# Output stores moved from plain DMAs on the sync queue to indirect scatter DMAs issued by GpSimd, addressed through an on-chip table of row numbers

A Trainium2 kernel in raw Bass, reviewed for correctness before it was run.

## The reference

~~~python
import numpy as np
import jax
import jax.numpy as jnp
def _softmax(x, axis=-1):
    return jax.nn.softmax(x, axis=axis)
def _gelu(x):
    return jax.nn.gelu(x, approximate=True)
def _silu(x):
    return jax.nn.silu(x)
def _sigmoid(x):
    return jax.nn.sigmoid(x)
def _layernorm(x, axis=-1, eps=1e-05):
    m = jnp.mean(x, axis=axis, keepdims=True)
    v = jnp.var(x, axis=axis, keepdims=True)
    return (x - m) / jnp.sqrt(v + eps)
def _scatter_add(tgt, idx, src, axis=0):
    return tgt.at[idx].add(src)
def _segment_sum(src, seg, n):
    return jax.ops.segment_sum(src, seg, n)
kernel_name = 'mk_vit_tower_d1_tok_img256_r4_34f72c'
def setup_inputs(seed: int=0):
    np.random.seed(seed)
    _w = jnp.asarray
    def _rec_inputs():
        import jax
        import jax.numpy as jnp
        _rk = jax.random.key(seed)
        x = -0.000392918 + 0.999932 * jax.random.normal(jax.random.fold_in(_rk, 1), (16, 1, 128, 512), jnp.float32)
        return x
    x = _rec_inputs()
    def _L0_tok_setup():
        import jax, jax.numpy as jnp
        import numpy as np
        PATCH = 8
        EMBED = 64
        N_MELS = 128
        N_FRAMES = 512
        BATCH = 64
        NUM_PATCHES = N_MELS // PATCH * (N_FRAMES // PATCH)
        key = jax.random.key(seed)
        k1, k2, k3, k4 = jax.random.split(key, 4)
        x = jax.random.normal(k1, (BATCH, 1, N_MELS, N_FRAMES), dtype=jnp.float32)
        W = jax.random.normal(k2, (EMBED, PATCH * PATCH), dtype=jnp.float32) * (1.0 / np.sqrt(PATCH * PATCH))
        b = jax.random.normal(k3, (EMBED,), dtype=jnp.float32) * 0.01
        pos_embed = jax.random.normal(k4, (1, NUM_PATCHES, EMBED), dtype=jnp.float32) * 0.02
        return {'x': x, 'W': W, 'b': b, 'pos_embed': pos_embed}
    _L0_tok_all = _L0_tok_setup()
    _L0_tok_in = {k: v for k, v in _L0_tok_all.items() if k in ('W', 'b', 'pos_embed')}
    del _L0_tok_all
    def _L0_attn_setup():
        import jax, jax.numpy as jnp
        import numpy as np
        IN_C = 64
        KEY_C = 64
        VAL_C = 64
        HEADS = 8
        key = jax.random.key(seed)
        ks = jax.random.split(key, 9)
        s = 0.02
        return {'x': jax.random.normal(ks[0], (4, 2048, IN_C), dtype=jnp.float32), 'Wk': jax.random.normal(ks[1], (KEY_C, IN_C), dtype=jnp.float32) * s, 'bk': jax.random.normal(ks[2], (KEY_C,), dtype=jnp.float32) * s, 'Wq': jax.random.normal(ks[3], (KEY_C, IN_C), dtype=jnp.float32) * s, 'bq': jax.random.normal(ks[4], (KEY_C,), dtype=jnp.float32) * s, 'Wv': jax.random.normal(ks[5], (VAL_C, IN_C), dtype=jnp.float32) * s, 'bv': jax.random.normal(ks[6], (VAL_C,), dtype=jnp.float32) * s, 'Wr': jax.random.normal(ks[7], (IN_C, VAL_C), dtype=jnp.float32) * s, 'br': jax.random.normal(ks[8], (IN_C,), dtype=jnp.float32) * s}
    _L0_attn_all = _L0_attn_setup()
    _L0_attn_in = {k: v for k, v in _L0_attn_all.items() if k in ('Wk', 'bk', 'Wq', 'bq', 'Wv', 'bv', 'Wr', 'br')}
    del _L0_attn_all
    def _L0_ffn_setup():
        import jax, jax.numpy as jnp
        import numpy as np
        D_MODEL = 64
        N_EXPERTS = 16
        HIDDEN = 128
        SCALE = 0.02
        key = jax.random.key(seed)
        ks = jax.random.split(key, 5)
        x = jax.random.normal(ks[0], (4, 2048, D_MODEL), dtype=jnp.float32)
        gate_w = jax.random.normal(ks[1], (D_MODEL, N_EXPERTS), dtype=jnp.float32) * SCALE
        gate_b = jnp.zeros((N_EXPERTS,), dtype=jnp.float32)
        w1 = jax.random.normal(ks[2], (N_EXPERTS, D_MODEL, HIDDEN), dtype=jnp.float32) * SCALE
        w2 = jax.random.normal(ks[3], (N_EXPERTS, D_MODEL, HIDDEN), dtype=jnp.float32) * SCALE
        w3 = jax.random.normal(ks[4], (N_EXPERTS, HIDDEN, D_MODEL), dtype=jnp.float32) * SCALE
        return {'x': x, 'gate_w': gate_w, 'gate_b': gate_b, 'w1': w1, 'w2': w2, 'w3': w3}
    _L0_ffn_all = _L0_ffn_setup()
    _L0_ffn_in = {k: v for k, v in _L0_ffn_all.items() if k in ('gate_w', 'gate_b', 'w1', 'w2', 'w3')}
    del _L0_ffn_all
    return {'x': x, 'L0_tok_W': _L0_tok_in['W'], 'L0_tok_b': _L0_tok_in['b'], 'L0_tok_pos_embed': _L0_tok_in['pos_embed'], 'L0_attn_Wk': _L0_attn_in['Wk'], 'L0_attn_bk': _L0_attn_in['bk'], 'L0_attn_Wq': _L0_attn_in['Wq'], 'L0_attn_bq': _L0_attn_in['bq'], 'L0_attn_Wv': _L0_attn_in['Wv'], 'L0_attn_bv': _L0_attn_in['bv'], 'L0_attn_Wr': _L0_attn_in['Wr'], 'L0_attn_br': _L0_attn_in['br'], 'L0_ffn_gate_w': _L0_ffn_in['gate_w'], 'L0_ffn_gate_b': _L0_ffn_in['gate_b'], 'L0_ffn_w1': _L0_ffn_in['w1'], 'L0_ffn_w2': _L0_ffn_in['w2'], 'L0_ffn_w3': _L0_ffn_in['w3']}
def reference(x, L0_tok_W, L0_tok_b, L0_tok_pos_embed, L0_attn_Wk, L0_attn_bk, L0_attn_Wq, L0_attn_bq, L0_attn_Wv, L0_attn_bv, L0_attn_Wr, L0_attn_br, L0_ffn_gate_w, L0_ffn_gate_b, L0_ffn_w1, L0_ffn_w2, L0_ffn_w3):
    import jax
    import jax.numpy as jnp
    def _L0_tok_ref(x, W, b, pos_embed):
        import jax, jax.numpy as jnp
        import numpy as np
        PATCH = 8
        EMBED = 64
        N_MELS = 128
        N_FRAMES = 512
        BATCH = 64
        NUM_PATCHES = N_MELS // PATCH * (N_FRAMES // PATCH)
        B = x.shape[0]
        mp, fp = (N_MELS // PATCH, N_FRAMES // PATCH)
        xs = x[:, 0]
        patches = xs.reshape(B, mp, PATCH, fp, PATCH).transpose(0, 1, 3, 2, 4).reshape(B, mp * fp, PATCH * PATCH)
        emb = jnp.einsum('bnk,ek->bne', patches, W) + b
        return emb + pos_embed
    def _L0_attn_ref(x, Wk, bk, Wq, bq, Wv, bv, Wr, br):
        import jax, jax.numpy as jnp
        import numpy as np
        IN_C = 64
        KEY_C = 64
        VAL_C = 64
        HEADS = 8
        n, N, c = x.shape
        xi = x.reshape(n, c, N)
        K = jnp.einsum('oc,ncs->nos', Wk, xi) + bk[None, :, None]
        Q = jnp.einsum('oc,ncs->nos', Wq, xi) + bq[None, :, None]
        V = jnp.einsum('oc,ncs->nos', Wv, xi) + bv[None, :, None]
        dk = KEY_C // HEADS
        dv = VAL_C // HEADS
        Kh = K.reshape(n, HEADS, dk, N)
        Qh = Q.reshape(n, HEADS, dk, N)
        Vh = V.reshape(n, HEADS, dv, N)
        Kh = jax.nn.softmax(Kh, axis=3)
        Qh = jax.nn.softmax(Qh, axis=2)
        ctx = jnp.einsum('nhks,nhvs->nhkv', Kh, Vh)
        att = jnp.einsum('nhkv,nhks->nhvs', ctx, Qh)
        agg = att.reshape(n, VAL_C, N)
        rep = jnp.einsum('ov,nvs->nos', Wr, agg) + br[None, :, None]
        out = rep + xi
        return jnp.transpose(out, (0, 2, 1))
    def _L0_ffn_ref(x, gate_w, gate_b, w1, w2, w3):
        import jax, jax.numpy as jnp
        import numpy as np
        D_MODEL = 64
        N_EXPERTS = 16
        HIDDEN = 128
        SCALE = 0.02
        n_experts = w1.shape[0]
        logits = jnp.einsum('bsd,de->bse', x, gate_w) + gate_b
        probs = jax.nn.softmax(logits, axis=-1)
        top_probs, top_idx = jax.lax.top_k(probs, 2)
        top_probs = top_probs / jnp.sum(top_probs, axis=-1, keepdims=True)
        dispatch = jnp.sum(jax.nn.one_hot(top_idx, n_experts, dtype=x.dtype) * top_probs[..., None], axis=-2)
        h1 = jnp.einsum('bsd,edh->bseh', x, w1)
        h2 = jnp.einsum('bsd,edh->bseh', x, w2)
        hidden = jax.nn.silu(h1) * h2
        expert_out = jnp.einsum('bseh,eho->bseo', hidden, w3)
        return jnp.einsum('bseo,bse->bso', expert_out, dispatch)
    h = _L0_tok_ref(x, L0_tok_W, L0_tok_b, L0_tok_pos_embed)
    h = h + _L0_attn_ref(_layernorm(h, axis=-1), L0_attn_Wk, L0_attn_bk, L0_attn_Wq, L0_attn_bq, L0_attn_Wv, L0_attn_bv, L0_attn_Wr, L0_attn_br)
    h = h + _L0_ffn_ref(_layernorm(h, axis=-1), L0_ffn_gate_w, L0_ffn_gate_b, L0_ffn_w1, L0_ffn_w2, L0_ffn_w3)
    return h
_drawn_inputs = setup_inputs
def setup_inputs(seed=0):
    import zlib
    import numpy as np
    out = dict(_drawn_inputs(seed))
    spreads = {'L0_ffn_gate_b': (0.0, 0.8)}
    factors = {'L0_tok_b': 6.007,
     'L0_tok_pos_embed': 2.849,
     'L0_attn_Wk': 8.0,
     'L0_attn_bk': 8.0,
     'L0_attn_Wq': 8.0,
     'L0_attn_bq': 8.0,
     'L0_attn_Wv': 8.0,
     'L0_attn_bv': 8.0,
     'L0_attn_Wr': 8.0,
     'L0_attn_br': 4.265,
     'L0_ffn_gate_w': 8.0,
     'L0_ffn_w1': 8.0,
     'L0_ffn_w2': 8.0,
     'L0_ffn_w3': 8.0}
    for name, (base, spread) in spreads.items():
        noise = np.random.default_rng([zlib.crc32(name.encode()), seed]).standard_normal(out[name].shape)
        drawn = base * np.exp(spread * noise) if base else spread * noise
        out[name] = jnp.asarray(drawn.astype(out[name].dtype))
    for name, factor in factors.items():
        out[name] = (out[name] * factor).astype(out[name].dtype)
    return out
~~~

## The kernel before

This version passed the check below.

Parts that the change does not touch are left out, as marked.

~~~python
from contextlib import ExitStack
import concourse.bass as bass
from concourse import mybir
F32 = mybir.dt.float32
F32R = mybir.dt.float32r
U32 = mybir.dt.uint32
ACT = mybir.ActivationFunctionType
ALU = mybir.AluOpType
AX_X = mybir.AxisListType.X
P = 128
IMAGES, MELS, FRAMES = 16, 128, 512
PATCH = 8
E = 64
MP, FP = MELS // PATCH, FRAMES // PATCH
TOKENS = MP * FP
ROWS = TOKENS // E
HEAD = 8
EXPERTS, HIDDEN = 16, 128
EPS = 1e-5
PAIRS = IMAGES // 2
BLOCKS = TOKENS // P
CHUNK = 512
TILES = CHUNK // P
CHUNKS = 2 * TOKENS // CHUNK
SLOTS = CHUNKS * EXPERTS
EPAIRS = EXPERTS // 2
SHIFTED = FRAMES - PATCH + 1
SILUS, HIDS, GATED = 4, 4, 4
EARLY = 2
EMBED, ADD1, ADD_BIAS = 0, (0, 1), (26, 27)
MEAN1, CENTER1, SQUARE1, VAR1, SCALE1 = (7, 9), (8, 9), (9, 11), (10, 12), (10, 11)
QKV = tuple(range(14, 22))
QKV_OUT = QKV
KPART, KTURN, KMAX, KSPREAD, KSUB = (19, 23), 26, 25, 27, (28, 29)
QMAX, QCENTER = (20, 25), (23, 24)
EXPS, KSUM, CONTEXT, CMASK, MIX, MSCALE = 31, 32, 33, 33, 35, 36
QSUM, QSCALE, QTURN = (33, 34), (33, 35), (38, 39)
ATTENDED, ADD2 = (40, 42), (40, 42)
MEAN2, CENTER2, SQUARE2, VAR2, SCALE2 = (41, 42), (41, 44), (42, 47), (45, 47), (46, 49)
ROUTE = {1: 0, 2: 16, 3: 33, 0: 51}
Z_TURN, Z_HI, Z_LO, LOGITS, LOGITS_OUT = 0, 0, 0, 3, 3
TOP, SHARES, GATES, GATES_TURN, GATES_OUT = 4, 5, 6, 8, 8
FOLD = {0: 5, 1: 5, 2: 7, 3: 12}
FINISH = {0: 5, 1: 5, 2: 7, 3: 11}
def vit_kernel(nc, x, tok_w, tok_b, pos, wk, bk, wq, bq, wv, bv, wr, br, gate_w, gate_b, w1, w2, w3, out):
    embed_dram = nc.dram_tensor("embed_scratch", (2, TOKENS, E), F32, kind="Internal").ap()
    gates_dram = nc.dram_tensor("gates_scratch", (2, EXPERTS, CHUNK), F32, kind="Internal").ap()
    with ExitStack() as ctx:
        def sb(name, shape, dt=F32):
            return ctx.enter_context(nc.sbuf_tensor(name, shape, dt))
        def bank(name):
            return ctx.enter_context(nc.psum_tensor(name, [P, 512], F32))
        def sem(name):
            return ctx.enter_context(nc.semaphore(name))
# ... lines 55 to 78 left out
        emb = sb("emb", [P, BLOCKS, 2, E])
        hx = sb("hx", [P, TOKENS])
        squares = sb("squares", [P, TOKENS])
        stats = [[sb(f"stats{n}_{k}", [P, 2 * BLOCKS]) for k in range(5)] for n in range(2)]
        qkv = sb("qkv", [P, BLOCKS, 3 * P])
# ... lines 84 to 92 left out
        mix = sb("mix", [P, P])
        qsT = sb("qsT", [P, TOKENS])
        h2 = sb("h2", [P, BLOCKS, 2, E])
        z = sb("z", [P, BLOCKS, 2, E])
        zs = [sb(f"zs{n}", [P, CHUNK], F32R) for n in range(CHUNKS)]
        residual = [sb(f"residual{n}", [P, TILES, E]) for n in range(CHUNKS)]
        logits_lo = sb("logits_lo", [P, TILES, EXPERTS])
        logits = sb("logits", [P, TILES, EXPERTS])
        top = sb("top", [P, TILES, 8])
        top_id = sb("top_id", [P, TILES, 8], U32)
        margin = sb("margin", [P, TILES])
        half_tanh = sb("half_tanh", [P, TILES])
        share = [sb(f"share{n}", [P, TILES]) for n in range(2)]
        hot = [sb(f"hot{n}", [P, TILES, EXPERTS]) for n in range(2)]
        weighted = [sb(f"weighted{n}", [P, TILES, EXPERTS]) for n in range(2)]
        gates = sb("gates", [P, TILES, EXPERTS])
        gatesT = sb("gatesT", [TILES * EXPERTS, P])
        gate_rows = [sb(f"gate_rows{n}", [P, EPAIRS, CHUNK]) for n in range(2)]
        silu = [sb(f"silu{n}", [P, CHUNK]) for n in range(SILUS)]
        hid = [sb(f"hid{n}", [P, CHUNK]) for n in range(HIDS)]
        gated = [sb(f"gated{n}", [P, CHUNK]) for n in range(GATED)]
        acc = [sb(f"acc{n}", [P, CHUNK]) for n in range(2)]
        result = [sb(f"result{n}", [P, TILES, E]) for n in range(2)]
        h1_ps = [bank(f"h1_ps{n}") for n in range(2)]
        h2_ps = [bank(f"h2_ps{n}") for n in range(2)]
        y_ps = bank("y_ps")
        tail_ps = bank("tail_ps")
        att_ps = [bank(f"att_ps{n}") for n in range(2)]
        passed = sem("passed")
        tok_w_loaded = sem("tok_w_loaded")
        embed_in = sem("embed_in")
        small_in = sem("small_in")
        experts_in = sem("experts_in")
        pool_const = sem("pool_const")
        setup_perm = sem("setup_perm")
        setup_turned = sem("setup_turned")
        setup_zero = sem("setup_zero")
        setup_done = sem("setup_done")
        positions_ready = sem("positions_ready")
        split_hi = sem("split_hi")
        experts_hi = sem("experts_hi")
# ... lines 134 to 186 left out
        shares_ready = sem("shares_ready")
        hot_ready = sem("hot_ready")
        weighted_ready = sem("weighted_ready")
        gates_ready = sem("gates_ready")
        gates_turned = sem("gates_turned")
        gatesT_ready = sem("gatesT_ready")
        gates_stored = sem("gates_stored")
        early_rows_in = [sem(f"early_rows_in{n}") for n in range(2)]
        gate_rows_in = [sem(f"gate_rows_in{n}") for n in range(2)]
        h1_done = sem("h1_done")
        h2_done = sem("h2_done")
        silu_done = sem("silu_done")
        hid_done = sem("hid_done")
        y_done = sem("y_done")
        gated_done = sem("gated_done")
        acc_done = sem("acc_done")
        folded = sem("folded")
        result_ready = sem("result_ready")
        result_out = [sem(f"result_out{n}") for n in range(2)]
        EMBED_DMAS = 1 + 1
        SMALL_DMAS = 8 + 1 + 6 + 2 + 1
        block = ctx.enter_context(nc.Block())
        def reuse(eng, last_use, count):
            if not isinstance(count, int) or count > 0:
                eng.wait_ge(last_use, count)
        def lone_wait(eng, signal, count):
            eng.wait_ge(signal, count)
            eng.sem_inc(passed, 1)
        def before(m, c):
            return (m, c - 1) if c else (m - 1, CHUNKS - 1)
        def projected(m, k):
            c, e = divmod(k, EXPERTS)
            if e % 2 == 0:
                return None
            if e >= 3:
                return m, c, (e - 3) // 2
            started = c > 0 or not isinstance(m, int) or m > 0
            return (*before(m, c), EPAIRS - 1) if started else None
        def place(c):
            t0 = c % (CHUNKS // 2) * TILES
            return c // (CHUNKS // 2), slice(t0, t0 + TILES)
        def split(m, c):
            return CHUNKS * m + (1, 3, 2, 4)[c]
        def uses(m, c):
            return CHUNKS // 2 * m + c // 2 + 1
        def for_slots(eng, attend, experts):
            for k in range(SLOTS):
                attend(0, k)
            for k in range(SLOTS):
                experts(0, k)
                attend(1, k)
            with eng.Fori(1, PAIRS - 1) as m:
                for k in range(SLOTS):
                    experts(m, k)
                    attend(m + 1, k)
            for k in range(SLOTS):
                experts(PAIRS - 1, k)
        def for_routes(m, k, route):
            for c in range(1, CHUNKS):
# ... lines 246 to 248 left out
        def _(sp):
            def load_rows(m):
                for b in range(2):
                    for i in range(PATCH):
                        row = x[2 * m + b, 0, i, :]
                        src = bass.AP(tensor=row.tensor, offset=row.offset,
                                      ap=[[1, PATCH], [PATCH * FRAMES, MP], [1, SHIFTED]])
                        p0 = b * E + i * PATCH
                        sp.dma_start(rows[p0:p0 + PATCH, :, 0:SHIFTED], src).then_inc(rows_in, 16)
            def spread_gates(m, c):
                n, ring = CHUNKS * m + c, c % 2
                lone_wait(sp, gatesT_ready, n + 1)
                sp.dma_start(gates_dram[ring].rearrange("e (t s) -> t e s", s=P),
                             gatesT[:, :]).then_inc(gates_stored, 16)
                lone_wait(sp, gates_stored, 16 * (n + 1))
                if not isinstance(n, int) or n > 1:
                    lone_wait(sp, gated_done, EPAIRS * (n - 1))
                for qs, rows_loaded in ((slice(0, EARLY), early_rows_in), (slice(EARLY, EPAIRS), gate_rows_in)):
                    for half in range(2):
                        src = gates_dram[ring].rearrange("(q a) t -> a q t", a=2)[half, qs]
                        sp.dma_start(gate_rows[ring][half * E:(half + 1) * E, qs, :],
                                     src.partition_broadcast(E)).then_inc(rows_loaded[ring], 16)
            def store(m, c):
                b, blocks = place(c)
                lone_wait(sp, result_ready, CHUNKS * m + c + 1)
                dst = out[2 * m + b, blocks.start * P:blocks.stop * P, :].rearrange("(t s) e -> s t e", s=P)
                sp.dma_start(dst, result[c % 2][:, :, :]).then_inc(result_out[c % 2], 16)
            def store_embedding(m):
                if not isinstance(m, int) or m > 0:
                    lone_wait(sp, attended, 2 * m)
                for u in range(2):
                    lone_wait(sp, emb_ready, 4 * m + 2 * u + 2)
                    for b in range(2):
                        dst = embed_dram[b, u * CHUNK:(u + 1) * CHUNK, :].rearrange("(t s) e -> s t e", s=P)
                        sp.dma_start(dst, emb[:, u * TILES:(u + 1) * TILES, b, :]).then_inc(emb_stored, 16)
            def load_channels(m):
                lone_wait(sp, emb_stored, 64 * (m + 1))
                for b in range(2):
                    sp.dma_start(hx[b * E:(b + 1) * E, :],
                                 embed_dram[b].rearrange("(c r) e -> c (r e)", r=ROWS)).then_inc(hx_in, 16)
            def pair(m, first, rows_left, pairs_left):
                if pairs_left:
                    store_embedding(m + 1)
                    load_channels(m + 1)
                if not first:
                    store(m - 1, 3)
                spread_gates(m, 1)
                if rows_left:
                    load_rows(m + 2)
                store(m, 0)
                spread_gates(m, 2)
                store(m, 1)
                spread_gates(m, 3)
                if pairs_left:
                    spread_gates(m + 1, 0)
                store(m, 2)
            def small(dst, src, loaded=small_in):
                sp.dma_start(dst, src).then_inc(loaded, 16)
            for d in range(2):
                small(tok_w_in[:, d, :], tok_w, tok_w_loaded)
            load_rows(0)
            small(emb_bias[:, :], tok_b.partition_broadcast(P), embed_in)
            small(pos_tok[:, :, :], pos[0].rearrange("(t s) e -> s t e", s=P), embed_in)
            for n, w in enumerate((wq, wk, wv, wr)):
                for d in range(2):
                    small(proj_in[:, n, d, :], w)
            store_embedding(0)
            for n, bias in enumerate((bq, bk, bv)):
                for d in range(2):
                    small(qkv_bias[:, n, d, :], bias.partition_broadcast(P))
            small(out_bias[:, :], br.partition_broadcast(P))
            load_channels(0)
            for d in range(2):
                small(gate_in[d * E:(d + 1) * E, :], gate_w)
            small(gate_bias[:, :], gate_b.partition_broadcast(P))
            for ring, w in enumerate((w1, w2)):
                for d in range(2):
                    raw = gate_rows[ring][d * E:(d + 1) * E, 0:4, :].rearrange("p a (b h) -> p (a b) h", h=HIDDEN)
                    sp.dma_start(raw, w.rearrange("e d h -> d e h")).then_inc(experts_in, 16)
            sp.dma_start(w3_sb[:, :, :], w3.rearrange("e h d -> h e d")).then_inc(experts_in, 16)
            load_rows(1)
            sp.wait_ge(experts_ready, 2)
            spread_gates(0, 0)
            pair(0, True, True, True)
            with sp.Fori(1, PAIRS - 2) as m:
                pair(m, False, True, True)
            pair(PAIRS - 2, False, False, True)
            pair(PAIRS - 1, False, False, False)
            store(PAIRS - 1, 3)
            for n in range(2):
                sp.wait_ge(result_out[n], 16 * PAIRS * CHUNKS // 2)
        @block.gpsimd
        def _(pool):
            gp = nc.gpsimd
            gp.memset(ident[:, :], 0.0).then_inc(pool_const, 1)
            gp.memset(fold[:, :], 0.0).then_inc(pool_const, 1)
            gp.memset(head_mask[:, :], 1.0).then_inc(pool_const, 1)
            gp.memset(ones[:, :], 1.0).then_inc(pool_const, 1)
            gp.memset(minus_half[:, :], -0.5).then_inc(pool_const, 1)
            gp.iota(expert_id[:, :], [[1, EXPERTS]], base=0, channel_multiplier=0,
                    allow_small_or_imprecise_dtypes=True).then_inc(pool_const, 1)
            pool.wait_ge(pool_const, 6)
            gp.affine_select(out=ident[:, :], in_=ident[:, :], compare_op=ALU.not_equal, fill=1.0,
                             base=0, pattern=[[-1, P]], channel_multiplier=1).then_inc(pool_const, 1)
            gp.affine_select(out=fold[:, :], in_=fold[:, :], compare_op=ALU.not_equal, fill=1.0,
                             base=0, pattern=[[-1, E]], channel_multiplier=1).then_inc(pool_const, 1)
            hm = head_mask[:, :].rearrange("p (g j) -> p g j", j=HEAD)
            gp.affine_select(out=hm, in_=hm, compare_op=ALU.is_ge, fill=0.0,
                             base=0, pattern=[[-HEAD, P // HEAD], [0, HEAD]], channel_multiplier=1).then_inc(pool_const, 1)
            pool.wait_ge(pool_const, 9)
            gp.affine_select(out=fold[:, :], in_=fold[:, :], compare_op=ALU.not_equal, fill=1.0,
                             base=-E, pattern=[[-1, E]], channel_multiplier=1).then_inc(pool_const, 1)
            gp.affine_select(out=hm, in_=hm, compare_op=ALU.is_ge, fill=0.0,
                             base=HEAD - 1, pattern=[[HEAD, P // HEAD], [0, HEAD]], channel_multiplier=-1).then_inc(pool_const, 1)
            hx_groups = hx[:, :].rearrange("p (g e) -> p g e", e=E)
            emb_groups = emb[:, :, :, :].rearrange("p t b e -> p (t b) e")
            h2_groups = h2[:, :, :, :].rearrange("p t b e -> p (t b) e")
            z_groups = z[:, :, :, :].rearrange("p t b e -> p (t b) e")
            q_heads = qkv[:, :, 0:P].rearrange("p t (g j) -> p t g j", j=HEAD)
            def norm_center(ln, m, u, dst, src):
                half = slice(u * BLOCKS, (u + 1) * BLOCKS)
                pool.wait_ge(mean_ready[ln], 2 * m + u + 1)
                mean = stats[ln][1][:, half].unsqueeze(2).broadcast_to([P, BLOCKS, E])
                gp.tensor_tensor(dst[:, half], src[:, half], mean, ALU.subtract).then_inc(centered[ln], 1)
            def norm_scale(ln, m, u, data):
                half = slice(u * BLOCKS, (u + 1) * BLOCKS)
                pool.wait_ge(var_ready[ln], 2 * m + u + 1)
                gp.tensor_tensor(stats[ln][4][:, half], stats[ln][3][:, half], minus_half[:, :],
                                 ALU.pow).then_inc(rstd_ready[ln], 1)
                pool.wait_ge(rstd_ready[ln], 2 * m + u + 1)
                rstd = stats[ln][4][:, half].unsqueeze(2).broadcast_to([P, BLOCKS, E])
                gp.tensor_tensor(data[:, half], data[:, half], rstd, ALU.mult).then_inc(normed[ln], 1)
            def attend(m, k):
                if k in CENTER1:
                    norm_center(0, m, CENTER1.index(k), hx_groups, hx_groups)
                if k in ADD_BIAS:
                    u = ADD_BIAS.index(k)
                    half = slice(u * BLOCKS, (u + 1) * BLOCKS)
                    if isinstance(m, int) and m == 0:
                        pool.wait_ge(small_in, 16 * SMALL_DMAS)
                    pool.wait_ge(emb_stored, 64 * (m + 1))
                    gp.tensor_tensor(emb_groups[:, half], emb_groups[:, half],
                                     out_bias[:, :].unsqueeze(1).broadcast_to([P, BLOCKS, E]), ALU.add).then_inc(bias_added, 1)
                if k in SCALE1:
                    norm_scale(0, m, SCALE1.index(k), hx_groups)
                if k in QKV_OUT and QKV_OUT.index(k) % 2 == 0:
                    t = QKV_OUT.index(k)
                    if isinstance(m, int) and m == 0 and t == 0:
                        pool.wait_ge(small_in, 16 * SMALL_DMAS)
                    pool.wait_ge(qkv_copied, BLOCKS // 2 * m + t // 2 + 1)
                    gp.tensor_tensor(qkv[:, t, :], qkv[:, t, :], qkv_bias[:, :, :, :].rearrange("p n d e -> p (n d e)"),
                                     ALU.add).then_inc(qkv_even, 1)
                for slots, signal, per_head, done in ((QCENTER, qmax_ready, qmax, q_shifted), (QSCALE, qinv_ready, qinv, q_ready)):
                    if k in slots:
                        u = slots.index(k)
                        half = slice(u * TILES, (u + 1) * TILES)
                        pool.wait_ge(signal, 2 * m + u + 1)
                        gp.tensor_tensor(q_heads[:, half], q_heads[:, half],
                                         per_head[:, half, :].unsqueeze(3).broadcast_to([P, TILES, P // HEAD, HEAD]),
                                         ALU.subtract if slots is QCENTER else ALU.mult).then_inc(done, 1)
                if k == KSUM:
                    pool.wait_ge(k_exp, m + 1)
                    reuse(pool, mix_ps_ready, m)
                    gp.tensor_tensor(ksum[:, :, :], qkv[:, 0:TILES, P:2 * P], qkv[:, TILES:BLOCKS, P:2 * P],
                                     ALU.add).then_inc(ksum_ready, 1)
                    pool.wait_ge(ksum_ready, 3 * m + 1)
                    gp.tensor_tensor(ksum[:, 0:2, :], ksum[:, 0:2, :], ksum[:, 2:4, :], ALU.add).then_inc(ksum_ready, 1)
                    pool.wait_ge(ksum_ready, 3 * m + 2)
                    gp.tensor_tensor(ksum[:, 0, :], ksum[:, 0, :], ksum[:, 1, :], ALU.add).then_inc(ksum_ready, 1)
                if k in CENTER2:
                    reuse(pool, z_turned, 2 * m)
                    norm_center(1, m, CENTER2.index(k), z_groups, h2_groups)
                if k in SCALE2:
                    norm_scale(1, m, SCALE2.index(k), z_groups)
            def accumulate(m, c, q):
                n = CHUNKS * m + c
                pool.wait_ge(gated_done, EPAIRS * n + q + 1)
                if q > 1:
                    pool.wait_ge(acc_done, (EPAIRS - 1) * n + q - 1)
                gp.tensor_tensor(acc[c % 2][:, :], acc[c % 2][:, :], gated[q % GATED][:, :],
                                 ALU.add).then_inc(acc_done, 1)
            def experts(m, k):
                at = projected(m, k)
                if at and at[2] > 0:
                    accumulate(*at)
            for_slots(pool, attend, experts)
            accumulate(PAIRS - 1, CHUNKS - 1, EPAIRS - 1)
        @block.scalar
        def _(act):
            sc = nc.scalar
            def route(m, c, step):
                n = CHUNKS * m + c
                b, blocks = place(c)
                if step == Z_HI:
                    if c < CHUNKS // 2:
                        act.wait_ge(z_turned, 2 * m + c + 1)
                        for i in range(2):
                            reuse(act, h2_done, EXPERTS * (n + 2 * i - CHUNKS + 1) if not isinstance(m, int) or m > 0 else 0)
                            img = slice(i * E, (i + 1) * E)
                            sc.activation(zs[c + 2 * i][img, :], tail_ps[img, :], ACT.Copy).then_inc(z_hi, 1)
                    reuse(act, result_ready, n - CHUNKS + 1)
                    sc.activation(residual[c][:, :, :], h2[:, blocks, b, :], ACT.Copy).then_inc(residual_kept, 1)
                if step == SHARES:
                    act.wait_ge(margin_ready, n + 1)
                    reuse(act, shares_ready, 2 * n)
                    sc.activation(half_tanh[:, :], margin[:, :], ACT.Tanh, scale=0.5).then_inc(tanh_ready, 1)
                if step == GATES_OUT:
                    act.wait_ge(gates_turned, n + 1)
                    reuse(act, gates_stored, 16 * n)
                    sc.activation(gatesT[:, :], tail_ps[0:TILES * EXPERTS, 0:P], ACT.Copy).then_inc(gatesT_ready, 1)
            def attend(m, k):
                if k in SQUARE1:
                    u = SQUARE1.index(k)
                    half = slice(u * CHUNK, (u + 1) * CHUNK)
                    act.wait_ge(centered[0], 2 * m + u + 1)
                    reuse(act, sq_sum_done[1], 2 * (m - 1) + u + 1 if not isinstance(m, int) or m > 0 else 0)
                    sc.activation(squares[:, half], hx[:, half], ACT.Square).then_inc(squared[0], 1)
                if k in QKV_OUT and QKV_OUT.index(k) % 2 == 0:
                    t = QKV_OUT.index(k)
                    act.wait_ge(qkv_ps_ready, BLOCKS * m + t + 1)
                    reuse(act, q_turned, 2 * m)
                    sc.activation(qkv[:, t, :], att_ps[0][:, 0:3 * P], ACT.Copy).then_inc(qkv_copied, 1)
                if k == EXPS:
# ... lines 472 to 475 left out
                if k in QTURN:
                    u = QTURN.index(k)
                    act.wait_ge(q_turned, 2 * m + u + 1)
                    reuse(act, attended, 2 * m)
                    sc.activation(qsT[:, u * CHUNK:(u + 1) * CHUNK], att_ps[u][:, :], ACT.Copy).then_inc(qsT_ready, 1)
                if k in SQUARE2:
# ... lines 482 to 488 left out
            def experts(m, k):
                g = SLOTS * m + k
                act.wait_ge(h1_done, g + 1)
                reuse(act, hid_done, g - SILUS + 1)
                sc.activation(silu[k % SILUS][:, :], h1_ps[k % 2][:, :], ACT.Silu).then_inc(silu_done, 1)
                for_routes(m, k, route)
            def attend_first(m, k):
                if isinstance(m, int) and m == 0 and k == KMAX:
                    act.wait_ge(experts_in, 16 * 5)
                    for raw, hi in zip(gate_rows, (w1_hi, w2_hi)):
# ... lines 499 to 503 left out
        def _(dve):
# ... lines 505 to 519 left out
            ve.tensor_tensor(pos_tok[:, :, :], pos_tok[:, :, :],
                             emb_bias[:, :].unsqueeze(1).broadcast_to([P, BLOCKS, E]), ALU.add).then_inc(positions_ready, 1)
            def setup_rest():
                dve.wait_ge(small_in, 16 * SMALL_DMAS)
# ... lines 524 to 537 left out
            def norm_sum(ln, m, u, data):
                half = slice(u * BLOCKS, (u + 1) * BLOCKS)
                ve.tensor_reduce(stats[ln][0][:, half], data[:, half], AX_X, ALU.add).then_inc(sum_done[ln], 1)
                dve.wait_ge(sum_done[ln], 2 * m + u + 1)
                ve.tensor_scalar(stats[ln][1][:, half], stats[ln][0][:, half], 1.0 / E, None, ALU.mult).then_inc(mean_ready[ln], 1)
            def norm_var(ln, m, u):
                half = slice(u * BLOCKS, (u + 1) * BLOCKS)
                dve.wait_ge(squared[ln], 2 * m + u + 1)
                ve.tensor_reduce(stats[ln][2][:, half], squares[:, u * CHUNK:(u + 1) * CHUNK].rearrange("p (g e) -> p g e", e=E),
                                 AX_X, ALU.add).then_inc(sq_sum_done[ln], 1)
                dve.wait_ge(sq_sum_done[ln], 2 * m + u + 1)
                ve.tensor_scalar(stats[ln][3][:, half], stats[ln][2][:, half], 1.0 / E, EPS,
                                 ALU.mult, ALU.add).then_inc(var_ready[ln], 1)
            def wait_qkv(m, u):
                dve.wait_ge(qkv_even, BLOCKS // 2 * m + TILES // 2 * (u + 1))
                dve.wait_ge(qkv_odd, BLOCKS // 2 * m + TILES // 2 * (u + 1))
            def attend(m, k):
                if k in ADD1:
# ... lines 556 to 561 left out
                    for b in range(2):
                        ve.tensor_tensor(emb[:, half, b, :],
                                         att_ps[u][:, :].rearrange("p (t b e) -> p t b e", t=TILES, b=2)[:, :, b, :],
                                         pos_tok[:, half, :], ALU.add).then_inc(emb_ready, 1)
                if k in MEAN1:
                    dve.wait_ge(hx_in, 32 * (m + 1))
# ... lines 568 to 570 left out
                if k in QKV_OUT and QKV_OUT.index(k) % 2 == 1:
# ... lines 572 to 574 left out
                    ve.tensor_tensor(qkv[:, t, :], att_ps[1][:, 0:3 * P], qkv_bias[:, :, :, :].rearrange("p n d e -> p (n d e)"),
                                     ALU.add).then_inc(qkv_odd, 1)
                if k in KPART:
                    u = KPART.index(k)
# ... lines 579 to 586 left out
                if k == KMAX:
                    dve.wait_ge(kpart_turned, m + 1)
                    ve.tensor_reduce(kmax[:, :], att_ps[0][:, 0:2 * P], AX_X, ALU.max).then_inc(kmax_ready, 1)
                    dve.wait_ge(kmax_ready, m + 1)
                    ve.tensor_scalar(kdiag[:, :], ident[:, :], kmax[:, 0:1], None, ALU.mult).then_inc(kdiag_ready, 1)
                if k in KSUB:
                    u = KSUB.index(k)
# ... lines 594 to 597 left out
                if k in QSUM:
                    u = QSUM.index(k)
                    half = slice(u * TILES, (u + 1) * TILES)
                    dve.wait_ge(q_exp, m + 1)
                    ve.tensor_reduce(qsum[:, half, :], q_heads[:, half], AX_X, ALU.add).then_inc(qsum_ready, 1)
                    dve.wait_ge(qsum_ready, 2 * m + u + 1)
                    ve.reciprocal(qinv[:, half, :], qsum[:, half, :]).then_inc(qinv_ready, 1)
# ... lines 605 to 607 left out
                if k == MSCALE:
                    dve.wait_ge(mix_ps_ready, m + 1)
                    ve.reciprocal(kinv[:, :], att_ps[1][:, P:P + 1]).then_inc(kinv_ready, 1)
                    dve.wait_ge(kinv_ready, m + 1)
                    ve.tensor_scalar(mix[:, :], att_ps[1][:, 0:P], kinv[:, 0:1], None, ALU.mult).then_inc(mix_ready, 1)
                if k in ADD2:
                    u = ADD2.index(k)
                    dve.wait_ge(attended, 2 * m + u + 1)
                    dve.wait_ge(bias_added, 2 * m + u + 1)
                    reuse(dve, residual_kept, CHUNKS * m)
                    half = slice(u * TILES, (u + 1) * TILES)
                    for b in range(2):
                        ve.tensor_tensor(h2[:, half, b, :],
                                         att_ps[u][:, :].rearrange("p (t b e) -> p t b e", t=TILES, b=2)[:, :, b, :],
                                         emb[:, half, b, :], ALU.add).then_inc(h2_ready, 1)
                if k in MEAN2:
                    dve.wait_ge(h2_ready, 4 * m + 2 * MEAN2.index(k) + 2)
# ... lines 625 to 629 left out
            def route(m, c, step):
                n = CHUNKS * m + c
                if step in (Z_LO, Z_LO + 1) and c < CHUNKS // 2:
                    i = step - Z_LO
                    img, other = slice(i * E, (i + 1) * E), slice((1 - i) * E, (2 - i) * E)
# ... lines 635 to 637 left out
                if step == LOGITS_OUT:
                    dve.wait_ge(logits_ps_ready, n + 1)
                    parts = tail_ps[:, 0:TILES * 2 * EXPERTS].rearrange("p (t h e) -> p t h e", h=2, e=EXPERTS)
                    ve.tensor_tensor(logits_lo[:, :, :], parts[:, :, 1, :],
                                     gate_bias[:, :].unsqueeze(1).broadcast_to([P, TILES, EXPERTS]),
                                     ALU.add).then_inc(logits_lo_ready, 1)
                    dve.wait_ge(logits_lo_ready, n + 1)
                    ve.tensor_tensor(logits[:, :, :], parts[:, :, 0, :], logits_lo[:, :, :], ALU.add).then_inc(logits_ready, 1)
                if step == TOP:
                    lone_wait(dve, logits_ready, n + 1)
                    for j in range(TILES):
                        ve.max(top[:, j, :], logits[:, j, :]).then_inc(top_ready, 1)
                    dve.wait_ge(top_ready, TILES * (n + 1))
                    reuse(dve, tanh_ready, n)
                    ve.tensor_tensor(margin[:, :], top[:, :, 0], top[:, :, 1], ALU.subtract).then_inc(margin_ready, 1)
                    for j in range(TILES):
                        ve.max_index(top_id[:, j, :], top[:, j, :], logits[:, j, :]).then_inc(top_id_ready, 1)
                if step == SHARES:
# ... lines 656 to 661 left out
                    for r in range(2):
                        ve.tensor_scalar(share[r][:, :], half_tanh[:, :], 0.5 - r, 0.5, ALU.mult, ALU.add).then_inc(shares_ready, 1)
                if step == GATES:
                    dve.wait_ge(hot_ready, 2 * (n + 1))
# ... lines 666 to 670 left out
                    dve.wait_ge(weighted_ready, 2 * (n + 1))
                    reuse(dve, gates_turned, n)
                    ve.tensor_tensor(gates[:, :, :], weighted[0][:, :, :], weighted[1][:, :, :],
                                     ALU.add).then_inc(gates_ready, 1)
            def weigh(m, c, q):
                n = CHUNKS * m + c
                others = EPAIRS - 1
                dve.wait_ge(y_done, EPAIRS * n + q + 1)
                if q in (0, EARLY):
                    dve.wait_ge((gate_rows_in if q else early_rows_in)[c % 2], 32 * uses(m, c))
                if q == 0:
                    reuse(dve, folded, n - 1)
                    dst = acc[c % 2]
                else:
                    reuse(dve, acc_done, others * n + q - GATED if q > GATED else others * (n - 1) + min(q + GATED, q % GATED + 4))
                    dst = gated[q % GATED]
                ve.tensor_tensor(dst[:, :], y_ps[:, :], gate_rows[c % 2][:, q, :], ALU.mult).then_inc(gated_done, 1)
            def finish(m, c):
                dve.wait_ge(folded, CHUNKS * m + c + 1)
                reuse(dve, result_out[c % 2], 16 * (uses(m, c) - 1))
                ve.tensor_tensor(result[c % 2][:, :, :], tail_ps[:, 0:TILES * E].rearrange("p (t e) -> p t e", e=E),
                                 residual[c][:, :, :], ALU.add).then_inc(result_ready, 1)
            def experts(m, k):
                c, e = divmod(k, EXPERTS)
                g = SLOTS * m + k
                started = c > 0 or not isinstance(m, int) or m > 0
                dve.wait_ge(silu_done, g + 1)
                dve.wait_ge(h2_done, g + 1)
                reuse(dve, y_done, SLOTS // 2 * m + (k - HIDS) // 2 + 1)
                ve.tensor_tensor(hid[k % HIDS][:, :], silu[k % SILUS][:, :], h2_ps[k % 2][:, :], ALU.mult).then_inc(hid_done, 1)
                if at := projected(m, k):
                    weigh(*at)
                if e == FINISH[c] and started:
                    finish(*before(m, c))
                for_routes(m, k, route)
            def attend_first(m, k):
                attend(m, k)
                if isinstance(m, int) and m == 0 and k == VAR1[0]:
                    setup_rest()
                if isinstance(m, int) and m == 0 and k in (KSUB[1], QTURN[1]):
                    split_low((KSUB[1], QTURN[1]).index(k))
            for_slots(dve, attend_first, experts)
            weigh(PAIRS - 1, CHUNKS - 1, EPAIRS - 1)
            finish(PAIRS - 1, CHUNKS - 1)
        @block.tensor
        def _(pe):
# ... lines 717 to 729 left out
            def attend(m, k):
                if k == EMBED:
                    reuse(pe, h2_ready, 4 * m)
                    lone_wait(pe, rows_in, 16 * 2 * PATCH * (m + 1))
                    for t in range(BLOCKS):
                        cols = samples[:, PATCH * P * t:PATCH * (P * (t + 1) - 1) + 1:PATCH]
# ... lines 736 to 784 left out
            def route(m, c, step):
                n = CHUNKS * m + c
                b, blocks = place(c)
                if step == Z_TURN and c < CHUNKS // 2:
                    if not isinstance(n, int) or n > 0:
                        pe.wait_ge(gatesT_ready, n)
# ... lines 791 to 805 left out
                if step == GATES_TURN:
                    if c > 0:
                        reuse(pe, result_ready, n - 1)
                    lone_wait(pe, gates_ready, n + 1)
                    te.transpose(tail_ps[0:TILES * EXPERTS, 0:P], gates[:, :, :].rearrange("p t e -> p (t e)"),
                                 ident[:, :]).then_inc(gates_turned, 1)
# ... lines 812 to 855 left out
_INS = ["x", "L0_tok_W", "L0_tok_b", "L0_tok_pos_embed", "L0_attn_Wk", "L0_attn_bk", "L0_attn_Wq", "L0_attn_bq",
        "L0_attn_Wv", "L0_attn_bv", "L0_attn_Wr", "L0_attn_br", "L0_ffn_gate_w", "L0_ffn_gate_b",
        "L0_ffn_w1", "L0_ffn_w2", "L0_ffn_w3"]
def kernel(**inputs):
# ... lines 860 to 864 left out
    for name in _INS:
        a = np.ascontiguousarray(inputs[name])
        arrays[f"in_{name}"] = a
        args.append(nc.dram_tensor(f"in_{name}", a.shape, mybir.dt.from_np(a.dtype), kind="ExternalInput").ap())
    out = nc.dram_tensor("out_0", (IMAGES, TOKENS, E), F32, kind="ExternalOutput").ap()
# ... lines 870 to 873 left out
~~~

## The change

The change takes the result stores off the sync queue, so that queue carries only loads, embedding stores and gate traffic. GpSimd builds a table `row_ids` of output row numbers once with an iota. It scatters each finished chunk with four indirect DMAs, one per 128-token tile, into `out` viewed as rows of 64 values. After the last chunk of each image pair it waits for the outstanding scatters and adds 2048 to the table, so the same columns address the next pair.

~~~diff
--- before.py
+++ after.py
@@ -111,8 +111,9 @@
         silu = [sb(f"silu{n}", [P, CHUNK]) for n in range(SILUS)]
         hid = [sb(f"hid{n}", [P, CHUNK]) for n in range(HIDS)]
         gated = [sb(f"gated{n}", [P, CHUNK]) for n in range(GATED)]
         acc = [sb(f"acc{n}", [P, CHUNK]) for n in range(2)]
+        row_ids = sb("row_ids", [P, CHUNKS * TILES], U32)
         result = [sb(f"result{n}", [P, TILES, E]) for n in range(2)]
         h1_ps = [bank(f"h1_ps{n}") for n in range(2)]
         h2_ps = [bank(f"h2_ps{n}") for n in range(2)]
         y_ps = bank("y_ps")
@@ -201,8 +202,9 @@
         gated_done = sem("gated_done")
         acc_done = sem("acc_done")
         folded = sem("folded")
         result_ready = sem("result_ready")
+        rows_named = sem("rows_named")
         result_out = [sem(f"result_out{n}") for n in range(2)]
         EMBED_DMAS = 1 + 1
         SMALL_DMAS = 8 + 1 + 6 + 2 + 1
         block = ctx.enter_context(nc.Block())
@@ -267,13 +269,8 @@
                     for half in range(2):
                         src = gates_dram[ring].rearrange("(q a) t -> a q t", a=2)[half, qs]
                         sp.dma_start(gate_rows[ring][half * E:(half + 1) * E, qs, :],
                                      src.partition_broadcast(E)).then_inc(rows_loaded[ring], 16)
-            def store(m, c):
-                b, blocks = place(c)
-                lone_wait(sp, result_ready, CHUNKS * m + c + 1)
-                dst = out[2 * m + b, blocks.start * P:blocks.stop * P, :].rearrange("(t s) e -> s t e", s=P)
-                sp.dma_start(dst, result[c % 2][:, :, :]).then_inc(result_out[c % 2], 16)
             def store_embedding(m):
                 if not isinstance(m, int) or m > 0:
                     lone_wait(sp, attended, 2 * m)
                 for u in range(2):
@@ -289,20 +286,15 @@
             def pair(m, first, rows_left, pairs_left):
                 if pairs_left:
                     store_embedding(m + 1)
                     load_channels(m + 1)
-                if not first:
-                    store(m - 1, 3)
                 spread_gates(m, 1)
                 if rows_left:
                     load_rows(m + 2)
-                store(m, 0)
                 spread_gates(m, 2)
-                store(m, 1)
                 spread_gates(m, 3)
                 if pairs_left:
                     spread_gates(m + 1, 0)
-                store(m, 2)
             def small(dst, src, loaded=small_in):
                 sp.dma_start(dst, src).then_inc(loaded, 16)
             for d in range(2):
                 small(tok_w_in[:, d, :], tok_w, tok_w_loaded)
@@ -333,11 +325,8 @@
             with sp.Fori(1, PAIRS - 2) as m:
                 pair(m, False, True, True)
             pair(PAIRS - 2, False, False, True)
             pair(PAIRS - 1, False, False, False)
-            store(PAIRS - 1, 3)
-            for n in range(2):
-                sp.wait_ge(result_out[n], 16 * PAIRS * CHUNKS // 2)
         @block.gpsimd
         def _(pool):
             gp = nc.gpsimd
             gp.memset(ident[:, :], 0.0).then_inc(pool_const, 1)
@@ -426,14 +415,35 @@
                 if q > 1:
                     pool.wait_ge(acc_done, (EPAIRS - 1) * n + q - 1)
                 gp.tensor_tensor(acc[c % 2][:, :], acc[c % 2][:, :], gated[q % GATED][:, :],
                                  ALU.add).then_inc(acc_done, 1)
+            def store(m, c):
+                n = CHUNKS * m + c
+                lone_wait(pool, result_ready, n + 1)
+                for j in range(TILES):
+                    t = c * TILES + j
+                    gp.indirect_dma_start(out.rearrange("i n e -> (i n) e"),
+                                          bass.IndirectOffsetOnAxis(ap=row_ids[:, t:t + 1], axis=0),
+                                          result[c % 2][:, j, :], None).then_inc(result_out[c % 2], 16)
+                if c == CHUNKS - 1:
+                    for ring in range(2):
+                        lone_wait(pool, result_out[ring], 16 * TILES * CHUNKS // 2 * (m + 1))
+                    gp.tensor_scalar(row_ids[:, :], row_ids[:, :], 2.0 * TOKENS, None, ALU.add).then_inc(rows_named, 1)
+                    lone_wait(pool, rows_named, m + 2)
             def experts(m, k):
+                c, e = divmod(k, EXPERTS)
                 at = projected(m, k)
                 if at and at[2] > 0:
                     accumulate(*at)
+                if e == FINISH[c] and (c > 0 or not isinstance(m, int) or m > 0):
+                    store(*before(m, c))
+            gp.iota(row_ids[:, :], [[P, CHUNKS * TILES]], base=0, channel_multiplier=1).then_inc(rows_named, 1)
+            pool.wait_ge(rows_named, 1)
             for_slots(pool, attend, experts)
             accumulate(PAIRS - 1, CHUNKS - 1, EPAIRS - 1)
+            store(PAIRS - 1, CHUNKS - 1)
+            for n in range(2):
+                pool.wait_ge(result_out[n], 16 * TILES * PAIRS * CHUNKS // 2)
         @block.scalar
         def _(act):
             sc = nc.scalar
             def route(m, c, step):
@@ -686,9 +696,9 @@
                     dst = gated[q % GATED]
                 ve.tensor_tensor(dst[:, :], y_ps[:, :], gate_rows[c % 2][:, q, :], ALU.mult).then_inc(gated_done, 1)
             def finish(m, c):
                 dve.wait_ge(folded, CHUNKS * m + c + 1)
-                reuse(dve, result_out[c % 2], 16 * (uses(m, c) - 1))
+                reuse(dve, result_out[c % 2], 16 * TILES * (uses(m, c) - 1))
                 ve.tensor_tensor(result[c % 2][:, :, :], tail_ps[:, 0:TILES * E].rearrange("p (t e) -> p t e", e=E),
                                  residual[c][:, :, :], ALU.add).then_inc(result_ready, 1)
             def experts(m, k):
                 c, e = divmod(k, EXPERTS)
~~~

## The check

The check is the build for the chip, then a run in the instruction-level simulator with its race detector on. The run must end, and the outputs must be finite and agree with the reference within bounds. The ways it can end:

A. it passes
B. a data race: two accesses to the same memory (SBUF, PSUM or DRAM) that nothing orders, a PSUM bank conflict among them
C. a semaphore race: a wait that different increments can meet, or an increment or clear that is not ordered with a wait and can change what the wait sees
D. deadlock or hang: instructions wait on each other for ever, whether the build finds the cycle, the simulator stops, or the run times out
E. NaN or inf turns up in an output or on the way
F. wrong values: finite, but they differ from the reference by more than the check allows
G. a read of memory that was never written or still holds another tile's data, or an access out of bounds
H. the build refuses the kernel: no space, an operand or instruction that the hardware rules do not allow, or a check of the builder such as low-precision accumulation
I. the chip stops the program with an error

## The review, before the run

**Indices.** `iota(row_ids, [[P, CHUNKS * TILES]], channel_multiplier=1)` gives `row_ids[p, t] = 128t + p` for t in 0..15. The old destination for chunk c, tile j was image `c // 2`, block `c % 2 * 4 + j`. That is row 1024(c//2) + 512(c%2) + 128j + p, which equals 128(4c + j) + p and matches `t = c * TILES + j`. Seven additions of 2048 bring the last pair to at most 14336 + 2047 = 16383, inside 16 × 1024 rows. The eighth addition is never used. All values lie below 2^24, so the fp32 add on U32 is exact. Indices within one DMA are unique.

**`row_ids` ordering.** The iota is followed by `pool.wait_ge(rows_named, 1)`. Before the update, Pool waits on both rings for 16·4·4//2·(m+1) = 128(m+1). Each ring carries two chunks of four DMAs per pair, so 128 is exact and no scatter can still be using the table. The update raises `rows_named` to m+2, and that is the value waited for before the next scatter.

**`result` ordering.** Pool waits `result_ready >= n + 1` before reading. DVE's `finish` waits `16 * TILES * (uses(m, c) - 1)`, which is 64 per earlier use of the ring. The next store on a ring follows that `finish`, so the threshold is the full total of issued increments and partial counts cannot meet it. The final wait is 16·4·8·4//2 = 1024, and each ring has 16 stores of 64.

**Trips.** Stores are issued at `FINISH[c]` for `before(m, c)`, skipping m = 0, c = 0, plus `store(PAIRS - 1, CHUNKS - 1)` at the end. That makes 32 stores in chunk order. In the loop, `before(m, 0)` yields `m - 1`, and the waits become 128m and m + 1, which are correct.

**Deadlock.** Pool now blocks at slots 5, 21, 39 and 59, ahead of its own `attend` for that slot. At slot 59 DVE's finish waits for a fold that PE issues at slot 60 (`FOLD[3]` is 12, `FINISH[3]` is 11). No attend slot of Pool lies beyond 49, and the last accumulate feeding that fold was issued at e = 1.
- At slot 39, PE's turn needs `q_ready` from Pool slots 33 and 35.
- At slot 21, DVE's earlier `wait_qkv` needs Pool slots 14 and 16.
- At slot 5, nothing on PE or DVE needs Pool's `CENTER1` (slots 8, 9) yet.

No visible cycle forms.

**Ordering lost from SP.** The old stores also made SP wait on `result_ready`. The `gates_dram[ring]` rewrite is still covered for c > 0 by PE's `reuse(pe, result_ready, n - 1)` before `GATES_TURN`, which leads to `gatesT_ready`. For c = 0, DVE's program order covers it through `gates_ready`. `gate_rows` keeps its explicit `gated_done` wait. `load_rows` still follows `emb_ready`. The final drain moved to Pool.

**Space and numerics.** `row_ids` costs 64 bytes per partition and one semaphore. Arithmetic on the outputs is unchanged.

**Least trusted place.** The four `indirect_dma_start` calls all name the whole of `out` and are in flight together, as are stores on the two rings. The bytes written are disjoint by index. A detector that judged them by the declared view instead of the actual rows would report unordered writes to DRAM. Next come builder rules: a U32 offset column, and `tensor_scalar` on U32 on GpSimd with a float immediate. The Trainium skill's page on DMA ties indirect transfers to the GpSimd queue and requires unique scatter indices within one DMA. Both hold here.

Chances: A 60%, B 18%, C 2%, D 5%, E 1%, F 3%, G 2%, H 8%, I 1%.

Forecast: A

## The result

The version passed the check. It also gave the right result on a Trainium2 chip.

## An earlier try

An earlier version of this change failed with a data race:

~~~text
RaceCondition: Single-core race (core 0)
WRITE(row_ids) without proper synchronization with prior op READ(row_ids) that updates result_out0 to 80, but this WRITE only waited on result_out0 >= 64.
Prior Instruction I-718 :  PL DMACopy out=[dt.float32@out_0_set:[[64, 16384], [1, 64]]] in=[dt.float32@result0_set:[[256, 128], [1, 64]], dt.uint32@row_ids_set+8:[[16, 128], [1, 1]], R[Pool_last_index_716]] queue=qPoolDynamic mode=Copy oob_is_err=True cce_op=AluOpType.bypass single_packet=False ant_dge_precooked=False  update:S[result_out0]+=16 update:S[rows_taken]++1
Current Instruction I-782 :  PL TensorScalarPtr wait:S[rows_taken]>=R[Pool_tmp_779] out=[dt.uint32@row_ids_set:[[16, 128], [1, 16]]] in=[dt.uint32@row_ids_set:[[16, 128], [1, 16]], 2048] op0=AluOpType.add reverse0=False op1=AluOpType.bypass reverse1=False apply_transpose=False is_tensor_scalar_addr=False is_scalar_tensor_tensor=False is_tensor_tensor_scan=False negate_second_output=False  update:S[rows_named]++1
~~~

From that version to this one:

~~~diff
--- before.py
+++ after.py
@@ -198,19 +198,18 @@
         h2_done = sem("h2_done")
         silu_done = sem("silu_done")
         hid_done = sem("hid_done")
         y_done = sem("y_done")
         gated_done = sem("gated_done")
         acc_done = sem("acc_done")
         folded = sem("folded")
         result_ready = sem("result_ready")
         rows_named = sem("rows_named")
-        rows_taken = sem("rows_taken")
         result_out = [sem(f"result_out{n}") for n in range(2)]
         EMBED_DMAS = 1 + 1
         SMALL_DMAS = 8 + 1 + 6 + 2 + 1
         block = ctx.enter_context(nc.Block())
         def reuse(eng, last_use, count):
             if not isinstance(count, int) or count > 0:
                 eng.wait_ge(last_use, count)
         def lone_wait(eng, signal, count):
             eng.wait_ge(signal, count)
@@ -413,28 +412,29 @@
             def accumulate(m, c, q):
                 n = CHUNKS * m + c
                 pool.wait_ge(gated_done, EPAIRS * n + q + 1)
                 if q > 1:
                     pool.wait_ge(acc_done, (EPAIRS - 1) * n + q - 1)
                 gp.tensor_tensor(acc[c % 2][:, :], acc[c % 2][:, :], gated[q % GATED][:, :],
                                  ALU.add).then_inc(acc_done, 1)
             def store(m, c):
                 n = CHUNKS * m + c
-                pool.wait_ge(result_ready, n + 1)
+                lone_wait(pool, result_ready, n + 1)
                 for j in range(TILES):
                     t = c * TILES + j
                     gp.indirect_dma_start(out.rearrange("i n e -> (i n) e"),
                                           bass.IndirectOffsetOnAxis(ap=row_ids[:, t:t + 1], axis=0),
-                                          result[c % 2][:, j, :], None, engine_sem=rows_taken).then_inc(result_out[c % 2], 16)
+                                          result[c % 2][:, j, :], None).then_inc(result_out[c % 2], 16)
                 if c == CHUNKS - 1:
-                    pool.wait_ge(rows_taken, CHUNKS * TILES * (m + 1))
+                    for ring in range(2):
+                        lone_wait(pool, result_out[ring], 16 * TILES * CHUNKS // 2 * (m + 1))
                     gp.tensor_scalar(row_ids[:, :], row_ids[:, :], 2.0 * TOKENS, None, ALU.add).then_inc(rows_named, 1)
-                    pool.wait_ge(rows_named, m + 2)
+                    lone_wait(pool, rows_named, m + 2)
             def experts(m, k):
                 c, e = divmod(k, EXPERTS)
                 at = projected(m, k)
                 if at and at[2] > 0:
                     accumulate(*at)
                 if e == FINISH[c] and (c > 0 or not isinstance(m, int) or m > 0):
                     store(*before(m, c))
             gp.iota(row_ids[:, :], [[P, CHUNKS * TILES]], base=0, channel_multiplier=1).then_inc(rows_named, 1)
             pool.wait_ge(rows_named, 1)
~~~

## Which parts matter

Each of these was run through the same check:

- the change without its part at lines 434 to 690 (from `for_slots(pool, attend, experts)`) of the kernel before: deadlocked ("DeadlockException: Deadlock detected! / simulate(): machine quiescent with 18 timeline(s) still parked — deadlock: /   core 0 I-1374: parked on SemWait { wait: SyncWait { sync_type: semaphore, id: 185, ant_name: Some("h1_done"), wait_mode: sem_ge_imm, wait_value: Some(64), wait_reg: None }, receive_overhead_ns: 4 }")

## Why

The version passes because each resource that moved to the Pool queue has a wait on the last completion that matters.

**The row table.** All scatters of a pair read `row_ids`, and one instruction rewrites it in place. The earlier try shows that this is the weak spot. It waited on `rows_taken`, which was passed to the scatter as `engine_sem`, and the detector refused it: the write "only waited on result_out0 >= 64" while the prior read "updates result_out0 to 80".

On ring 0, chunk 0's four scatters bring the count to 64, so 80 is the fifth scatter. That is chunk 2, j = 0, t = 8, which matches `row_ids_set+8`. The 64 fits DVE's `finish` for chunk 2, which waits for chunk 0's scatters and reaches Pool through `result_ready`. No wait on `result_out0` covered the later scatters on that ring. The detector did not accept `rows_taken` as the end of the scatter's read of its offsets.

The new version waits on both rings with `lone_wait(pool, result_out[ring], 16 * TILES * CHUNKS // 2 * (m + 1))`. Each ring takes two chunks of four scatters per pair, or 128, so the threshold equals everything issued and a partial count cannot meet it. Naming ring 0 only would leave open the table reads of ring 1's second chunk in the pair (not run).

**After the rewrite.** `lone_wait(pool, rows_named, m + 2)` holds the next scatter until the new rows exist. The iota gives 1 and the update for pair m gives m + 2. The Trainium skill's GPSIMD Engine Reference says that program order does not order the Q7 cores against each other, so that both instructions are on Pool does not by itself order them.

**The result buffers.** Each chunk now adds 64 to its ring, and DVE waits `16 * TILES * (uses(m, c) - 1)`. With the old factor of 16, chunk 2 could overwrite `result[0]` after a quarter of chunk 0's increments (not run alone).

**Addresses.** `row_ids[p, t]` is 128t + p with t = 4c + j, the same row as the old destination. Seven additions of 2048 reach 16383 at most, and the eighth is not used.

**Progress.** The run with a part left out deadlocked. In the old numbering the store call, the iota, the last store and the DVE factor all fall in lines 434 to 690. If all are gone, no instruction raises `result_out`, because the SP stores are gone too.

DVE's first reuse of ring 0 is `finish` of chunk 2, at slot 48 + 11 = 59 of pair 0. It waits for 16 that never comes. The report names `h1_done` at 64, which is ACT's wait at slot 63 of pair 0, four slots later. That fits PE stalling behind DVE, though PE's own wait is in lines left out.

In the full version Pool issues chunk 0's scatters at slot 21 in its code, and DVE needs them at slot 59. Pool's store of chunk 2 at its slot 59 waits on that same `finish`, after Pool's last accumulate for chunk 2 at slot 49.

**Not settled.** The tool text shows a scatter's output as the whole of `out`, `[[64, 16384], [1, 64]]`, yet overlapping scatters are not reported. Whether the detector uses the actual rows or another rule is not shown. The fix also turned plain waits into `lone_wait`, and no run separates that from the change of semaphore.

## On a chip

A simulator pass alone would leave open whether the scatters read their offsets and `result` in time on silicon; here a Trainium2 run also gave the right result, though the printed text does not say how many runs. The waits rest on the Trainium skill's DMA page, by which only the full increment means that the data has landed and the indices of one scatter must be unique; the code meets both.

## The review in hindsight

The forecast was right. The step that decided it is the `row_ids` ordering: "128 is exact and no scatter can still be using the table." The earlier try failed at exactly that place, with a count that the detector did not accept as completion of the scatters.

The review put its least trust in the overlapping declared range of `out`. The tool text confirms that a scatter carries the whole of `out` as its output, so the worry had a basis, but it did not become a report. The table rewrite was the place that had really broken, and it got one short paragraph. That paragraph did not say why a wait on the scatters' `engine_sem`, as in the earlier try, would be refused.

The deadlock part ended with "No visible cycle forms". It listed the right slots, but much of PE's code is left out, so that step was a judgement that the passing run closed.

## What to carry to other kernels

When a DMA reads its addresses from an on-chip table, treat the table as a source buffer: before rewriting it, make sure that every DMA that used it is complete, here by waiting for the full completion count on both rings. In the earlier try a separate engine semaphore did not satisfy the race detector. Move the issuing calls and the waits together, since a wait whose increments are gone can deadlock the kernel and the report may name a wait several slots away.
